# A change to a kernel

A Trainium2 kernel in raw Bass for eight cores. Each change is traced through the code before it is run; then its result is given, and at the end why.

## The inputs

From the reference program:

~~~python
kernel_name = 'mk_macaron_d1_jaxref_1024_383fa0'
~~~

The reference program's inputs, by name, type and shape, before any split over the cores:

~~~text
L0_attn_tokens: float32 [8, 2048, 1024]
L0_attn_Wq: float32 [1024, 1024]
L0_attn_bq: float32 [1024]
L0_attn_Wk: float32 [1024, 1024]
L0_attn_bk: float32 [1024]
L0_attn_Wv: float32 [1024, 1024]
L0_attn_bv: float32 [1024]
L0_attn_Wo: float32 [1024, 1024]
L0_attn_bo: float32 [1024]
L0_attn_dist_scale: float32 []
L0_attn_W1: float32 [1024, 4096]
L0_attn_b1: float32 [4096]
L0_attn_W2: float32 [4096, 1024]
L0_attn_b2: float32 [1024]
L0_attn_ln1_g: float32 [1024]
L0_attn_ln1_b: float32 [1024]
L0_attn_ln2_g: float32 [1024]
L0_attn_ln2_b: float32 [1024]
L0_ffn_Ws1: float32 [1024, 512]
L0_ffn_Ws2: float32 [512, 1024]
L0_ffn_W1: float32 [8, 1024, 512]
L0_ffn_W2: float32 [8, 512, 1024]
L0_ffn_Wr: float32 [1024, 8]
~~~

## The kernel

This version passes the check below. Parts that the changes do not touch are left out, as marked.

~~~python
import contextlib
import itertools
import numpy as np
import concourse.bass as bass
import concourse.mybir as mybir
from concourse.bass_utils import run_bass_kernel_spmd
F32 = mybir.dt.float32
BF16 = mybir.dt.bfloat16
I32 = mybir.dt.int32
AF = mybir.ActivationFunctionType
ALU = mybir.AluOpType
AX = mybir.AxisListType
T = 2048
D = 1024
NDC = 8
# ... lines 16 to 27 left out
def as8(a):
    return a.rearrange("p (c f) -> p c f", c=8)
class Once:
    def __init__(self, eng, before=None):
        self.eng = eng
        self.met = dict(before or {})
    def wait_ge(self, sem, v):
        if v > 0 and self.met.get(sem.num, 0) < v:
            self.eng.wait_ge(sem, v)
            self.met[sem.num] = v
# ... lines 38 to 57 left out
        self.up, self.logit, self.relu, self.square, self.lt = (
            one("up"), one("logit"), one("relu"), one("square"), one("lt"))
# ... lines 60 to 69 left out
        self.d_y = many("d_y", 4)
        self.d_tr = many("d_tr", 2)
        self.d_xt = many("d_xt", 4)
        self.d_xn3 = one("d_xn3")
        self.d_out = many("d_out", 4)
        self.sc, self.exp, self.pm, self.pv = one("sc"), one("exp"), one("pm"), one("pv")
        self.den, self.rec, self.at = one("den"), one("rec"), one("at")
        self.fill, self.half = one("fill"), one("half")
# ... lines 78 to 80 left out
        self.xn3, self.sq3 = one("xn3"), one("sq3")
# ... lines 82 to 86 left out
        self.w1, self.w2, self.x, self.st = many("w1", "w2", "x", "st")
        self.up, self.relu, self.hs, self.down, self.acc, self.sum = many("up", "relu", "hs", "down", "acc", "sum")
# ... lines 89 to 92 left out
class Kern:
    def __init__(self, nc, es):
        self.nc = nc
        def din(name, shape, dtype=F32):
            return nc.dram_tensor(name, shape, dtype, kind="ExternalInput").ap()
        def dint(name, shape, dtype):
            return nc.dram_tensor(name, shape, dtype, kind="Internal").ap()
# ... lines 100 to 117 left out
        self.out_d = nc.dram_tensor("out", [T, D], F32, kind="ExternalOutput").ap()
        self.wcS1 = dint("wcS1", [128, 4096], BF16)
        self.wcS2 = dint("wcS2", [128, 4096], BF16)
        self.wcWo = dint("wcWo", [2, 128, 4096], BF16)
        self.wcW1 = dint("wcW1", [8, 128, 4096], BF16)
# ... lines 123 to 128 stand in the diff
        self.KT = sb("KT", [128, 8 * T], BF16)
        self.VV = sb("VV", [128, VCOLS], BF16)
        self.QP = sb("QP", [128, 8 * 1024], BF16)
# ... lines 132 to 134 left out
        self.HT = sb("HT", [128, 8 * 512], BF16)
        self.HT3 = self.HT[:, :].rearrange("p (c t) -> p c t", c=8)
        self.H1 = sb("H1", [128, 16 * 512], BF16)
        self.Y = sb("Y", [128, 4 * D], F32)
        self.XT = sb("XT", [128, D], F32)
        self.SG = sb("SG", [128, 2 * D], BF16)
# ... lines 141 to 144 left out
        self.wr = sb("wr", [128, 72], BF16)
# ... lines 146 to 187 left out
    def bank(self, i):
        return self.PS[:, 512 * i:512 * (i + 1)]
# ... lines 190 to 207 left out
    def ytile(self, tt):
        return self.Y[:, D * tt:D * tt + D]
# ... lines 210 to 216 left out
        lo, step = vbase(j), 256 if j == 0 else 192
        return self.VV[:, lo:lo + 8 * step].rearrange("p (q c) -> p q c", c=step)[:, :, 64:step - 64]
    def v_dst(self, j, hh):
        lo, step = vbase(j), 256 if j == 0 else 192
# ... lines 221 to 225 left out
        o = 256 * (h // 2) + 128 * (h % 2)
        return self.VV[0:h, o:o + 128]
    def q_of(self, p):
# ... lines 229 to 234 stand in the diff
    def __init__(self):
        self.stat = {}
# ... lines 237 to 266 left out
class Op:
    def __init__(self, name, on, behind, rank, late):
        self.name = name
        self.on = on
        self.behind = behind
        self.rank = rank
        self.late = late
        self.missing = 0
        self.seq = 0
        self.ready = 0.0
# ... lines 277 to 282 stand in the diff
        self.heirs = {}
        self.fills = []
        self.fill_share = []
        self.bank_of = {}
# ... lines 287 to 294 left out
    def op(self, name, on, behind, rank=2, late=0.0):
        o = Op(name, dict(on), list(behind), rank, late)
        o.seq = len(self.ops)
        self.ops[name] = o
        return o
    def attention(self):
        for n in range(512):
            tb, p, uc = n // 128, (n // 16) % 8, n % 16
            g = n // 16
            if n % 2 == 0:
                behind = [("exp", n - 1)] if n else []
# ... lines 306 to 309 left out
            behind = [("scores", n - n % 2)] + ([("pv", n - 4)] if n > 3 else [])
            self.op(("exp", n), {"ACT": 1.018}, behind, 3)
            self.op(("mul", n), {"DVE": 0.69}, [("exp", n)], 3)
            behind = [("mul", n)] + ([("norm", g - 1)] if uc == 0 and g else [])
            self.op(("pv", n), {"PE": 0.431}, behind)
            if uc == 15:
                self.op(("rec", g), {"ACT": 1.93}, [("pv", n)] + ([("norm", g - 1)] if g else []), 0)
                behind = [("rec", g)] + ([("wo_row", tb - 1, 3, 1)] if p == 0 and tb else [])
                self.op(("norm", g), {"DVE": 1.41}, behind, 0)
            if tb and uc == 0:
                behind = [("scores", 16 * (g - 3) - 2), ("q_store", tb, p)]
                self.op(("q_load", g), {"SP": 0.7}, behind + ([("q_load", g - 1)] if g > 8 else []), 1, late=2.5)
    def product(self, key, mms, behind, outs, share):
        for i, (name, length, more) in enumerate(mms):
            self.fills.append((name, length, list(more) + (list(behind) if i == 0 else []), i == 0, i == len(mms) - 1,
                               key))
        for name, on, more, rank in outs:
            self.op(name, on, [mms[-1][0]] + list(more), rank)
        self.freed_by[key] = outs[-1][0]
        self.fill_share.append((len(self.fills), share))
    def products(self):
        MM = 0.2165
        either = lambda a, d: {"ACT": a, "DVE": d}
        xn2 = []
        def proj(which, p, tq):
            behind = []
            if which == "q" and p >= 4:
                behind = [("load", ("Wq1",))]
            mms = [(("proj", which, p, tq, dc), MM, ()) for dc in range(NDC)]
            if which == "k":
                outs = [(("k_out", p, tq), either(0.69, 0.75), (), 1)]
            elif tq == 0:
                more = [("scores", 16 * (p - 3) - 2)] if p >= 4 else []
                outs = [(("q_out", p, tq), either(0.69, 0.75), more, 1)]
            else:
                k = len(self.q_order) % 4
                more = [("q_store",) + self.q_order[-4]] if len(self.q_order) >= 4 else []
# ... lines 347 to 366 left out
        for dh in range(2):
            mms = [(("row", dh, p), MM, ()) for p in range(8)]
            self.product(("row", dh), mms, [("load", ("wo", 0, dh))], [(("row_out", dh), {"DVE": 0.69},
                                                                        [("row_load",)], 1)], 0)
        for j in range(3):
            self.op(("split", j), {"DVE": 0.69 if j == 2 else 1.95}, [("split", j - 1)] if j else [("row_out", 1)], 3)
            self.op(("bo", j), {"SP": 0.6}, [("split", j)] + ([("bo", j - 1)] if j else []), 3, late=3.0)
        for q in later[14:]:
            proj("q", *q)
        self.y_after = xn2[-1]
        for p in range(4, 8):
# ... lines 378 to 389 stand in the diff
                    order = [(fg, fc, lo, 256) for lo in (0, 256) for fg in (0, 1, 2) for fc in range(4)] + order[12:]
# ... lines 391 to 396 stand in the diff
                order = [(dh, tt) for dh in range(2) for tt in range(4)]
                if fh == 1:
                    order = [(dh, tt) for tt in range(4) for dh in range(2)]
                for dh, tt in order:
                    mms = []
                    for g in range(16):
                        more = [("load", ("w2", b, dh, 2 * fh + g // 8))] if g % 8 == 0 else []
                        more += self.up_outs(b, fh, g)
# ... lines 405 to 434 stand in the diff
    @staticmethod
    def up_outs(b, fh, g):
        fg, fc = 4 * fh + g // 4, g % 4
        return [("up_out", b, fg, fc, lo) for lo in ((0, 256) if fg < 3 else (0,))]
    @staticmethod
    def dn_last(b, fh):
        return ("dn", b, fh, 1, 3, 15)
    def rows(self, b):
# ... lines 443 to 449 stand in the diff
                self.op(("stat_a", what, b, tt), dv(0.69), [first], 2)
                self.op(("stat_b", what, b, tt), dv(0.99), [("stat_a", what, b, tt)], 0)
        for tt in range(4):
            self.op(("l1_center", b, tt), dv(1.28), [("stat_b", "l1", b, tt), ("load", ("ga", b))], 2)
            self.op(("rs", "l1", b, tt), sg(0.49), [("stat_b", "l1", b, tt)], 0)
            more = [("l1_out", b, tt - 1)] if tt else []
# ... lines 456 to 468 stand in the diff
            self.op(("rs", "l2", b, tt), sg(0.49), [("stat_b", "l2", b, tt)], 0)
            self.op(("z", b, tt), dv(1.28), [("rs", "l2", b, tt), ("l2_center", b, tt), ("xb", b, tt)], 2)
            self.op(("l3_neg", b, tt), dv(0.15), [("stat_b", "l3", b, tt)], 2)
# ... lines 472 to 487 stand in the diff
        for fh in range(2):
            order += [("w1", fg) for fg in range(4 * fh, 4 * fh + 4)]
            order += [("w2", dh, fq) for dh in range(2) for fq in (2 * fh, 2 * fh + 1)]
        return order + [("s1",), ("s2",)]
    def used_up(self, name):
        kind = name[0]
        if kind == "Wq1":
            return self.proj_end
# ... lines 496 to 499 left out
        if kind == "w1":
            fg = name[2]
# ... lines 502 to 505 left out
        if kind == "s1":
            lo, hi = self.moe_parts(name[1])[-1]
            return ("s1", name[1], lo, hi, 3, 7)
        lo, hi = self.moe_parts(name[1])[-1]
        return ("s2", name[1], lo, 3, 1, 3)
    def loads(self):
# ... lines 512 to 514 left out
        for i, name in enumerate(order):
            if i < 2:
                behind = []
            elif i == 2:
                behind = [("proj", "k", 3, 3, 7)]
            elif i == 3:
                behind = [("proj", "q", 3, 3, 7)]
            else:
                behind = [self.used_up(order[i - 4])]
            if i > 1:
                behind.append(("issue", order[i - 1]))
            o = self.op(("issue", name), {"POOL" if name[0] == "Wq1" else "SP": 3.2}, behind, 8)
            self.op(("load", name), {}, [("issue", name)], late=2.3)
            if name[0] in ("wo", "w1", "w2", "s1", "s2"):
                o.ready = 11.0 * (copies[name[0:1] + name[2:]] + 1) + 20.0
    def run(self):
        end, waits = {}, {}
        pe = {}
        for name, length, behind, first, final, key in self.fills:
            pe[name] = self.op(name, {"PE": length}, behind)
        for o in self.ops.values():
            o.missing = len(set(o.behind))
            for x in set(o.behind):
# ... lines 538 to 543 left out
        stream = self.fills
        banks = {6: 0.0, 7: 0.0}
        self.bank_by = {6: None, 7: None}
        state = {"f": 0, "s": 0, "v": 0, "bank": None, "wide": False, "open": False}
# ... lines 548 to 556 stand in the diff
                return 1e9
            return total[tb] + (total[tb + 1] - total[tb] - ahead) * u / 64.0 + (head if tb == 0 else 0) * (1 - u / 64.0)
        def done(o, t):
            end[o.name] = t
            for h in self.heirs.get(o.name, ()):
# ... lines 562 to 569 left out
        def start(o, e, t):
# ... lines 571 to 573 left out
            length = o.on[e]
# ... lines 575 to 584 left out
        def tensor():
# ... lines 586 to 594 left out
            if state["f"] < len(stream):
                name, length, behind, first, final, key = stream[state["f"]]
                o = pe[name]
                if not o.missing:
                    t = max(o.ready, free["PE"])
                    if first:
                        known = [(max(x, 0.0), k) for k, x in banks.items() if x is not None]
                        if known:
                            x, k = min(known)
                            state["bank"] = k
# ... lines 605 to 608 left out
                return None
            t = min(c[0] for c in cand)
            now = {c[1]: c[2] for c in cand if c[0] <= t + 1e-9}
# ... lines 612 to 618 stand in the diff
                if not o.on:
                    done(o, o.ready + o.late)
                elif "PE" not in o.on:
                    for e in o.on:
                        waiting[e].append(o)
        keys = {x[0]: x for x in stream}
        outs = {v: k for k, v in self.freed_by.items()}
        while True:
# ... lines 627 to 662 left out
            else:
                name, length, behind, first, final, key = keys[o.name]
# ... lines 665 to 685 left out
        self.no = {}
        self.out = {}
        self.grp = {}
# ... lines 689 to 692 left out
        for name, length, behind, first, final, key in self.fills:
# ... lines 694 to 751 left out
def tensor_first(K, F, S, te, w):
    def v_half(j, hh):
# ... lines 754 to 762 left out
        for dc in range(NDC):
            m = te.matmul(K.bank(6 + hh), K.xnT2(dc, 128 * j, 128), wt[:, dc, :], start=dc == 0, stop=dc == 7,
                          skip_group_check=True)
        m.then_inc(S.v_mm, 1)
    wr = as8(K.wr[:, 0:64])
    for k in range(16 + VAL):
# ... lines 769 to 799 left out
        if on(DOWN):
# ... lines 801 to 804 left out
            for dh in range(2):
                w.wait_ge(S.add, 2 * i + dh - 2)
                for fc in range(4):
                    m = te.matmul(K.bank(3 + (2 * i + dh) % 3), K.hs1(b, fc)[:, 128 * tt:128 * tt + 128],
                                  K.ws2[:, fc, 512 * dh:512 * dh + 512], start=fc == 0, stop=fc == 3,
                                  skip_group_check=True)
# ... lines 811 to 813 left out
        if k - VAL == 14:
# ... lines 815 to 817 left out
            te.matmul(K.bank(2)[0:1, 0:1], K.fm[:, 0:1], K.ones[:, 0:1], start=True, stop=True,
                      skip_group_check=True).then_inc(S.rflag, 1)
def tensor_general(K, S, G, te, w, again):
# ... lines 821 to 826 left out
    for tb in range(4):
        for ex in range(NE):
# ... lines 829 to 838 left out
            for tt in range(4):
                for dh in range(2):
                    w.wait_ge(G.acc, d - 3)
                    for fc in range(4):
                        m = te.matmul(K.bank(4 + d % 4), h[:, 512 * fc + 128 * tt:512 * fc + 128 * tt + 128],
                                      w2[:, fc, 512 * dh:512 * dh + 512], start=fc == 0, stop=fc == 3,
                                      skip_group_check=True)
# ... lines 846 to 869 left out
def tensor_main(K, F, P, S, te, w):
    wr = as8(K.wr[:, 0:64])
    for st in P.steps:
        kind = st[0]
        if kind == "scores":
            first = st[1]
            tb, p, uc = first // 128, (first // 16) % 8, first % 16
# ... lines 877 to 953 left out
        elif kind == "wo_row":
# ... lines 955 to 958 left out
            te.matmul(K.bank(P.bank_of[("wo", b, tt, dh)]), K.sel[:, 128 * dh:128 * dh + 128], K.bo6[:, :],
                      start=False, stop=True, skip_group_check=True).then_inc(S.fill, 1)
        elif kind == "up":
            b, fg, fc, lo, nn, dc = st[1:]
# ... lines 963 to 971 left out
            m = te.matmul(K.bank(P.bank_of[key])[:, 0:nn], as8(K.slot(kk))[:, dc, 128 * fc:128 * fc + 128],
                          K.HT[:, 512 * dc + lo:512 * dc + lo + nn], start=dc == 0, stop=dc == 7,
                          skip_group_check=True)
            if dc == 7:
                m.then_inc(S.fill, 1)
        elif kind == "dn":
# ... lines 978 to 989 left out
            if g == 15:
                m.then_inc(S.fill, 1)
            elif g == 7 and tt == 3:
                m.then_inc(S.half, 1)
        elif kind == "s1":
            b, lo, hi, fc, dc = st[1:]
            key = ("s1", b, lo, fc)
            kk, v = P.load_at[("s1", b)]
            if dc == 0:
                w.wait_ge(S.d_ring[kk % 4], v)
                bank_ready(S, P, w, key)
                for tt in range(hi):
                    s, v = P.tr_at[("l3", b, tt)]
# ... lines 1003 to 1009 stand in the diff
            b, lo, hi, tt, dc = st[1:]
            key = ("lg", b, lo)
# ... lines 1012 to 1018 stand in the diff
        elif kind == "s2":
            b, lo, tt, dh, fc = st[1:]
            key = ("s2", b, tt, dh)
            kk, v = P.load_at[("s2", b)]
# ... lines 1023 to 1025 left out
            hi = dict(P.moe_parts(b))[lo]
            w.wait_ge(S.sq3, P.no[("sq3", b, lo, hi, fc)])
# ... lines 1028 to 1030 left out
            if fc == 3:
                m.then_inc(S.fill, 1)
        elif kind == "flag_mm":
# ... lines 1034 to 1036 left out
            te.matmul(K.bank(P.bank_of[("flag",)])[0:1, 0:1], K.fm[:, 1:2], K.ones[:, 0:1], start=True, stop=True,
                      skip_group_check=True).then_inc(S.fill, 1)
# ... lines 1039 to 1142 left out
def vector_general(K, S, G, ve, w, again):
# ... lines 1144 to 1147 left out
    for tb in range(4):
# ... lines 1149 to 1167 left out
        for tt in range(4):
# ... lines 1169 to 1171 left out
            ve.scalar_tensor_tensor(tmp, accs[:, D * tt:D * tt + D], 0.5, tmp, ALU.mult, ALU.add).then_inc(G.sum, 1)
# ... lines 1173 to 1190 left out
    w.wait_ge(S.d_sp[6], 32)
    if p >= 4:
        w.wait_ge(S.sc, 16 * (p - 3))
# ... lines 1194 to 1199 stand in the diff
    for st in P.steps:
        kind = st[0]
        if P.where[st] != "DVE":
            continue
        if kind == "mul":
            n = st[1]
            tb, uc = n // 128, n % 16
# ... lines 1207 to 1212 left out
        elif kind == "norm":
# ... lines 1214 to 1216 left out
            if p == 0 and g:
                w.wait_ge(S.fill, P.grp[("wo", g // 8 - 1, 3, 1)])
# ... lines 1219 to 1222 left out
        elif kind == "k_out":
            p, tq = st[1:]
            key = ("k", p, tq)
            w.wait_ge(S.fill, P.grp[key])
# ... lines 1227 to 1230 left out
        elif kind == "q_out":
            p, tq = st[1:]
            key = ("q", p, tq)
            w.wait_ge(S.fill, P.grp[key])
# ... lines 1235 to 1238 left out
            else:
                dst = K.SG[:, q_stage_free(F, P, S, w, p, tq)]
            ve.tensor_scalar(dst, K.bank(P.bank_of[key]), 0.125, K.bqc[:, p:p + 1], ALU.mult, ALU.add
                             ).then_inc(copied, 1)
        elif kind == "up_out":
            b, fg, fc, lo = st[1:]
            key = ("up", b, fg, fc, lo)
            g = 4 * fg + fc
# ... lines 1247 to 1252 stand in the diff
            dh = st[1]
            xh = K.XT[0:1, 512 * dh:512 * dh + 512]
            w.wait_ge(S.fill, P.grp[("row", dh)])
            w.wait_ge(S.d_rowc, 32)
            ve.tensor_add(xh, K.bank(P.bank_of[("row", dh)])[0:1, :], xh).then_inc(copied, 1)
        elif kind == "split":
            j = st[1]
            f = K.XT[0:1, :]
            hi = K.XT[32 * j + 32:32 * j + 33, 0:512].bitcast(BF16)
            w.wait_ge(copied, P.out[("row_out", 1)][1])
            w.wait_ge(S.split, 2 * j)
            ve.tensor_copy(hi, f).then_inc(S.split, 1)
            if j < 2:
                w.wait_ge(S.split, 2 * j + 1)
                ve.tensor_sub(f, f, hi).then_inc(S.split, 1)
                w.wait_ge(S.split, 2 * j + 2)
        elif kind == "wo_out":
            b, tt, dh = st[1:]
            i = 4 * b + tt
# ... lines 1272 to 1278 stand in the diff
            b, fh, dh, tt = st[1:]
            key = ("dn", b, fh, dh, tt)
            yh = K.ytile(tt)[:, 512 * dh:512 * dh + 512]
            w.wait_ge(S.fill, P.grp[key])
            w.wait_ge(S.fin, P.no[("l1_fin", b, tt)])
            if fh:
                w.wait_ge(copied, P.out[("dn_out", b, 0, dh, tt)][1])
            ve.tensor_add(yh, K.bank(P.bank_of[key]), yh).then_inc(copied, 1)
        elif kind == "sq3":
            b, lo, hi, fc = st[1:]
            hf = K.H1[:, 512 * fc + 128 * lo:512 * fc + 128 * hi]
            w.wait_ge(S.copied["ACT"], P.out[("s1_out", b, lo, hi, fc)][1])
            ve.tensor_mul(hf, hf, hf).then_inc(S.sq3, 1)
        elif kind == "lg_out":
            b, lo, hi = st[1:]
            key = ("lg", b, lo)
            w.wait_ge(S.fill, P.grp[key])
            ve.tensor_copy(K.LT[:, 32 * b + 8 * lo:32 * b + 8 * hi], K.bank(P.bank_of[key])[:, 8 * lo:8 * hi]
                           ).then_inc(copied, 1)
# ... lines 1298 to 1304 stand in the diff
            what, b, tt = st[1:]
            if what == "l1":
                w.wait_ge(copied, P.out[("wo_out", b, tt, 0)][1])
                w.wait_ge(copied, P.out[("wo_out", b, tt, 1)][1])
# ... lines 1309 to 1311 left out
            else:
                w.wait_ge(S.z, P.no[("z", b, tt)])
# ... lines 1314 to 1317 left out
        elif kind == "l1_center":
            b, tt = st[1:]
            kk, v = P.load_at[("ga", b)]
            ga = K.slot(kk).bitcast(F32)
# ... lines 1322 to 1326 left out
        elif kind == "l1_out":
            b, tt = st[1:]
            ga = K.slot(P.load_at[("ga", b)][0]).bitcast(F32)
# ... lines 1330 to 1337 left out
            ve.scalar_tensor_tensor(K.SG[:, D * k:D * k + D], K.ytile(tt), K.small(P.small_no[("l1", b, tt)])[2],
                                    ga[:, D:2 * D], ALU.mult, ALU.add).then_inc(S.x1n, 1)
        elif kind == "l1_fin":
            b, tt = st[1:]
            w.wait_ge(S.x1n, P.no[("l1_out", b, tt)])
# ... lines 1343 to 1345 left out
        elif kind == "xb":
# ... lines 1347 to 1349 left out
            ve.tensor_add(K.xt(b, tt), K.xt(b, tt), gc[:, D:2 * D]).then_inc(S.xb, 1)
# ... lines 1351 to 1357 left out
        elif kind == "z":
# ... lines 1359 to 1361 left out
            w.wait_ge(S.xb, P.no[("xb", b, tt)])
# ... lines 1363 to 1400 left out
        sc.activation(K.stag[s], K.xs[i], AF.Identity, bias=nm or c[3], scale=rs or c[2]).then_inc(S.apply, 1)
# ... lines 1402 to 1406 left out
        sc.activation(K.v_dst(j, hh), K.v_src(hh), AF.Identity, bias=0.0, scale=1.0).then_inc(S.v_out, 1)
# ... lines 1408 to 1432 left out
def scalar_general(K, S, G, sc, w, again):
# ... lines 1434 to 1436 left out
    for tb in range(4):
# ... lines 1438 to 1443 left out
        if again:
            for tt in range(4):
# ... lines 1446 to 1456 left out
                sc.activation(K.SG[:, 0:D], tmp, AF.Identity, bias=nm, scale=rs).then_inc(G.xn, 1)
# ... lines 1458 to 1463 left out
def scalar_main(K, F, P, S, sc, w):
    copied = S.copied["ACT"]
    for st in P.steps:
        kind = st[0]
# ... lines 1468 to 1488 left out
        elif kind == "k_out":
            p, tq = st[1:]
            key = ("k", p, tq)
            w.wait_ge(S.fill, P.grp[key])
# ... lines 1493 to 1496 left out
        elif kind == "q_out":
            p, tq = st[1:]
            key = ("q", p, tq)
            w.wait_ge(S.fill, P.grp[key])
# ... lines 1501 to 1504 left out
            else:
                dst = K.SG[:, q_stage_free(F, P, S, w, p, tq)]
            sc.activation(dst, K.bank(P.bank_of[key]), AF.Identity, bias=K.bqc[:, p:p + 1], scale=0.125
                          ).then_inc(copied, 1)
        elif kind == "up_out":
            b, fg, fc, lo = st[1:]
            key = ("up", b, fg, fc, lo)
            g = 4 * fg + fc
# ... lines 1513 to 1518 stand in the diff
            b, lo, hi, fc = st[1:]
            key = ("s1", b, lo, fc)
            w.wait_ge(S.fill, P.grp[key])
            sc.activation(K.H1[:, 512 * fc + 128 * lo:512 * fc + 128 * hi],
                          K.bank(P.bank_of[key])[:, 0:128 * (hi - lo)], AF.Relu).then_inc(copied, 1)
# ... lines 1524 to 1529 left out
        elif kind == "l3_out":
# ... lines 1531 to 1534 left out
            w.wait_ge(S.neg, 32 + P.no[("l3_neg", b, tt)])
# ... lines 1536 to 1538 left out
            w.wait_ge(S.nm, 32 + P.no[st])
            w.wait_ge(S.d_tr[s], P.tr_before[("l3", b, tt)])
            sc.activation(K.SG[:, D * s:D * s + D], K.ytile(tt), AF.Identity, bias=c[3], scale=c[2]
                          ).then_inc(S.xn3, 1)
# ... lines 1543 to 1545 left out
def sync_first(K, F, S, sp, w):
    for i in range(4):
        sp.dma_start(K.xs[i], K.x0_d[128 * i:128 * i + 128, :]).then_inc(S.d_x[i], 16)
    sp.dma_start(K.ac, K.ds_d.broadcast_to([128, 1])).then_inc(S.d_cols, 16)
    sp.dma_start(K.cols, K.cols_d).then_inc(S.d_cols, 16)
    for i in range(4, 16):
        sp.dma_start(K.xs[i], K.x0_d[128 * i:128 * i + 128, :]).then_inc(S.d_x[i], 16)
    for j in range(8):
        sp.dma_start(K.wide[:, 496 * j:496 * j + 496], K.widea_d[:, 496 * j:496 * j + 496]).then_inc(S.d_wide, 16)
    sp.dma_start(K.XT[0:1, :], K.rows_d[1:2, :]).then_inc(S.d_ra, 16)
    sp.dma_start(K.GC[0:1, 0:D], K.rows_d[3:4, :]).then_inc(S.d_ra, 16)
    for k in range(16 + VAL):
        if 0 <= k - ROW2 < 16:
# ... lines 1559 to 1562 left out
            sp.dma_start(K.x1_d[128 * i:128 * i + 128, :], K.xs[i]).then_inc(S.d_sp[i % 8], 16)
        if 0 <= k - ROW2 - 1 < 16:
# ... lines 1565 to 1570 left out
            sp.dma_start_transpose(K.xnT2tile(i), K.stag[s]).then_inc(S.d_t2[s], 16)
        if k == 16:
            w.wait_ge(S.row, 1)
            sp.dma_start(K.rowc_d, K.XT[0:1, :]).then_inc(S.d_rowc, 16)
            sp.dma_start(K.GC.rearrange("p (r d) -> p r d", r=2),
                         K.rows_d[4:6, :].unsqueeze(0).broadcast_to([128, 2, D])).then_inc(S.d_gc, 16)
# ... lines 1577 to 1597 left out
def piece_free(P, S, w, name):
# ... lines 1599 to 1610 left out
    if old[0] == "ga":
        for tt in range(4):
            w.wait_ge(S.x1n, P.no[("l1_out", old[1], tt)])
    elif old[0] == "w2" and old[3] % 2 == 0:
        w.wait_ge(S.half, P.half[end])
    else:
        w.wait_ge(S.fill, P.grp[P.group_of[end]])
def sync_main(K, F, P, S, sp, w):
    copy_no = {name: i for i, name in enumerate(P.copies())}
    for st in P.steps:
        kind = st[0]
        if P.where[st] != "SP":
            continue
        if kind == "q_load":
            g = st[1]
            tb, p = g // 8, g % 8
            w.wait_ge(S.sc, 16 * (g - 3))
            w.wait_ge(S.d_qs[P.q_slot[(tb, p)]], P.qs_at[(tb, p)])
            w.wait_ge(S.d_ql, 16 * (g - 8))
            sp.dma_start(K.q_of(p), K.q_d[tb, p]).then_inc(S.d_ql, 16)
        elif kind == "q_store":
# ... lines 1632 to 1636 left out
            sp.dma_start(K.q_d[tq, p], K.SG[:, 512 * k:512 * k + 512]).then_inc(S.d_qs[k], 16)
        elif kind == "issue":
# ... lines 1639 to 1642 left out
            if name[0] == "ga":
                sp.dma_start(K.slot(k).bitcast(F32).rearrange("p (r d) -> p r d", r=2),
                             K.rows_d[0:2, :].unsqueeze(0).broadcast_to([128, 2, D])).then_inc(S.d_ring[k % 4], 16)
            else:
# ... lines 1647 to 1649 left out
                sp.dma_start(K.slot(k), src[name[2:]] if len(name) > 2 else src).then_inc(S.d_ring[k % 4], 16)
        elif kind == "row_load":
            w.wait_ge(S.d_rowc, 16)
            sp.dma_start(K.XT[0:1, :], K.rows_d[2:3, :]).then_inc(S.d_rowc, 16)
        elif kind == "bo":
            j = st[1]
            hi = K.XT[32 * j + 32:32 * j + 33, 0:512].bitcast(BF16)
            w.wait_ge(S.split, 2 * j + 1)
            for dh in range(2):
                w.wait_ge(S.d_bo[dh], 16 * j)
                sp.dma_start(K.bo6[3 * dh + j:3 * dh + j + 1, :], hi[:, 512 * dh:512 * dh + 512]
                             ).then_inc(S.d_bo[dh], 16)
        elif kind == "x1":
            b, tt = st[1:]
            i = 4 * b + tt
# ... lines 1665 to 1673 stand in the diff
            k, v = P.tr_at[("l1", b, tt)]
            w.wait_ge(S.x1n, P.no[("l1_out", b, tt)])
# ... lines 1676 to 1683 stand in the diff
        elif kind == "x1_again":
            b, tt = st[1:]
            i = 4 * b + tt
            if b == 3:
                w.wait_ge(S.sc, 512)
# ... lines 1689 to 1709 stand in the diff
            for tt in range(4):
# ... lines 1711 to 1724 stand in the diff
    po.dma_start(K.ws1, K.Ws1_d.rearrange("(c p) f -> p c f", p=128)).then_inc(S.d_ws1, 16)
    w.wait_ge(S.d_x[3], 16)
    po.dma_start(K.ws2, K.Ws2_d.rearrange("(c p) f -> p c f", p=128)).then_inc(S.d_ws2, 16)
    po.dma_start(K.sel[:, :], K.sel_d).then_inc(S.d_sel, 16)
    w.wait_ge(S.d_x[7], 16)
    for k in range(2):
        po.dma_start(as8(K.slot(k)), piece(K.Wv_d, 0, k)).then_inc(S.d_wv, 16)
    for k in range(16 + VAL):
        j = k - VAL
        if 0 <= j < 16:
# ... lines 1735 to 1737 left out
            if j >= 10:
                w.wait_ge(S.up, 16)
# ... lines 1740 to 1748 left out
        if k == ROW2 + 12:
# ... lines 1750 to 1752 left out
            po.dma_start(as8(K.slot(2)), piece(K.Wk_d, 0, 0)).then_inc(S.d_wk0, 16)
        if k == ROW2 + 16:
# ... lines 1755 to 1759 left out
            po.dma_start(as8(K.slot(3)), piece(K.Wq_d, 0, 0)).then_inc(S.d_wq0, 16)
# ... lines 1761 to 1763 left out
            po.dma_start(as8(K.HT[:, :]), piece(K.Wk_d, 0, 1)).then_inc(S.d_wk1, 16)
def pool_general(K, S, G, po, w, again):
    w1 = K.VV[:, 0:4096].rearrange("p (c f) -> p c f", c=8)
    w2 = K.VV[:, 4096:8192].rearrange("p (c f) -> p c f", c=4)
    for n in range(4 * NE):
        ex = n % NE
        w.wait_ge(G.up, 4 * n)
# ... lines 1771 to 1788 left out
def pool_main(K, F, P, S, po, w):
# ... lines 1790 to 1793 left out
    po.dma_start(as8(K.slot(4)), piece(K.Wq_d, 0, 1)).then_inc(S.d_wq1, 16)
# ... lines 1795 to 1825 left out
def settled_main(P, S, w):
    for k in range(2):
        w.wait_ge(S.d_wc[k], 16 * ((len(P.copies()) - k + 1) // 2))
        w.wait_ge(S.d_bo[k], 48)
        w.wait_ge(S.d_tr[k], P.tr_cnt[k])
# ... lines 1831 to 1839 stand in the diff
    w.wait_ge(S.d_xn3, 64)
def settled_engines(P, S, w):
    w.wait_ge(S.rt, 32)
    w.wait_ge(S.fill, P.ng)
    w.wait_ge(S.copied["DVE"], P.copies_of["DVE"])
# ... lines 1845 to 1858 left out
def whole(K, F, P, S, eng, first, general, main):
# ... lines 1860 to 1869 left out
    w.wait_ge(S.copied["DVE"], P.out[("flag_out",)][1])
# ... lines 1871 to 1882 left out
        K = Kern(nc, es)
        S = Sems(nc, es)
        F = First()
        P = Plan()
# ... lines 1887 to 1940 left out
~~~

## The check

Each version is built for the chip and then run in the instruction-level simulator with its race detector on. The run must end, and the outputs must be finite and agree with the reference within bounds. A version can fail by a data race, a semaphore race, a deadlock, NaN or inf, wrong values, a read of memory that it has not written, or a refusal by the build. The simulator fills memory that was never written with NaN and refuses most reads of bytes that still belong to an earlier tile.

## Change 1, to the kernel above

~~~diff
--- before.py
+++ after.py
@@ -123,6 +123,7 @@
         self.wcW2 = dint("wcW2", [2, 4, 128, 4096], BF16)
         self.x1_d = dint("x1sp", [T, D], F32)
         self.q_d = dint("qsp", [4, 8, 128, 512], BF16)
+        self.z_d = dint("zsp", [T, D], F32)
         self.xn3_d = dint("xn3sp", [128, NDC * T], BF16)
         self.rowc_d = dint("rowc", [1, D], F32)
         sb = lambda name, shape, dtype: es.enter_context(nc.sbuf_tensor(name, shape, dtype))
@@ -229,6 +230,12 @@
         return self.QP[:, 512 * (p % 4):512 * (p % 4) + 512]
     def eb(self, n):
         return self.EB[:, 1024 * (n % 4):1024 * (n % 4) + 1024]
+    def xn3t(self, b):
+        return self.HT[:, :] if b == 3 else self.H1[:, 4096:8192]
+    def zt(self, b, tt):
+        if b == 3:
+            return self.ytile(tt)
+        return self.H1[:, 2048:4096].bitcast(F32) if tt % 2 else self.XT[:, :]
     def xt(self, b, tt):
         return self.KT[:, 2 * D * tt:2 * D * tt + 2 * D].bitcast(F32) if b == 3 else self.XT[:, :]
 class First:
@@ -277,6 +284,8 @@
 class Plan:
     FLY = 0.12
     COPIED = 235.0
+    LIGHT = 0.5
+    WO = ((0, 0), (1, 0), (0, 1), (1, 1), (2, 0), (3, 0), (2, 1), (3, 1))
     OVER = 0.09
     def __init__(self):
         self.ops = {}
@@ -378,12 +387,13 @@
             proj("q", p, 1)
         self.proj_end = xn2[-1]
         for b in range(4):
-            for tt in range(4):
-                for dh in range(2):
-                    mms = [(("wo", b, tt, dh, p), MM, ()) for p in range(8)]
-                    mms += [(("wo_row", b, tt, dh), MM, [("bo", 2)])]
-                    self.product(("wo", b, tt, dh), mms, [("norm", 8 * b + 7), ("load", ("wo", b, dh))],
-                                 [(("wo_out", b, tt, dh), {"DVE": 0.74}, [("x1", b, tt)], 1)], b + 1)
+            for tt, dh in self.WO:
+                mms = [(("wo", b, tt, dh, p), MM, ()) for p in range(8)]
+                mms += [(("wo_row", b, tt, dh), MM, [("bo", 2)])]
+                self.product(("wo", b, tt, dh), mms, [("norm", 8 * b + 7), ("load", ("wo", b, dh))],
+                             [(("wo_out", b, tt, dh), {"DVE": 0.74}, [("x1", b, tt)], 1)], b + 1)
+            if b:
+                self.experts(b - 1, b + 1)
             for fh in range(2):
                 order = [(fg, fc, 0, 512) for fg in range(4 * fh, 4 * fh + 4) for fc in range(4)]
                 if fh == 0:
@@ -391,6 +401,10 @@
                 for fg, fc, lo, nn in order:
                     behind = [("load", ("w1", b, fg))] + [("l1_tr", b, tt) for tt in range((lo + nn) // 128)]
                     more = [self.dn_last(b, 0)] if fh else [self.proj_end] if b == 0 else []
+                    if b and fg == 1:
+                        more += [("out", b - 1, 1), ("out", b - 1, 3)]
+                    elif b and fg in (2, 3):
+                        more += [("xn3_store", b - 1)]
                     mms = [(("up", b, fg, fc, lo, nn, dc), MM * nn / 512 + 0.012 * (nn < 512), ()) for dc in range(NDC)]
                     on = either(0.69, 0.75) if nn == 512 else either(0.473, 0.45)
                     self.product(("up", b, fg, fc, lo), mms, behind, [(("up_out", b, fg, fc, lo), on, more, 1)], b + 1)
@@ -405,30 +419,34 @@
                         mms.append((("dn", b, fh, dh, tt, g), MM, more))
                     self.product(("dn", b, fh, dh, tt), mms, [], [(("dn_out", b, fh, dh, tt), {"DVE": 0.69},
                                                                    [("l1_fin", b, tt)], 1)], b + 1)
-            for lo, hi in self.moe_parts(b):
-                for fc in range(4):
-                    nn = 128 * (hi - lo)
-                    length = MM * nn / 512 + 0.012
-                    mms = [(("s1", b, lo, hi, fc, dc), length, ()) for dc in range(NDC)]
-                    self.product(("s1", b, lo, fc), mms, [("load", ("s1", b))] + [("l3_tr", b, tt) for tt in range(hi)],
-                                 [(("s1_out", b, lo, hi, fc), {"ACT": 0.39 if nn > 128 else 0.27}, (), 1)], b + 1)
-                    self.op(("sq3", b, lo, hi, fc), {"DVE": 0.29 if nn > 128 else 0.23}, [("s1_out", b, lo, hi, fc)], 1)
-                mms = [(("lg", b, lo, hi, tt, dc), 0.045, ()) for tt in range(lo, hi) for dc in range(NDC)]
-                self.product(("lg", b, lo), mms, [], [(("lg_out", b, lo, hi), {"DVE": 0.16}, (), 1)], b + 1)
-                for tt in range(lo, hi):
-                    for dh in range(2):
-                        mms = [(("s2", b, lo, tt, dh, fc), MM, [("sq3", b, lo, hi, fc)]) for fc in range(4)]
-                        more = [("router_a",)] if 4 * b + tt == 15 else []
-                        self.product(("s2", b, tt, dh), mms, [("load", ("s2", b))],
-                                     [(("moe_out", b, tt, dh), {"DVE": 0.69}, more, 1)], b + 1)
-                    i = 4 * b + tt
-                    self.op(("out", b, tt), {"SP": 1.7}, [("moe_out", b, tt, 0), ("moe_out", b, tt, 1)], 2, late=2.0)
-            self.op(("xn3_store", b), {"SP": 3.5}, [("lg", b, *self.moe_parts(b)[-1], 3, 7)], 8, late=4.0)
+        self.experts(3, 4)
         self.op(("router_a",), {"DVE": 1.3}, [("lg_out", 3, 3, 4)], 0)
         self.op(("router_exp",), {"ACT": 0.2}, [("router_a",)], 0)
         self.op(("router_b",), {"DVE": 1.6}, [("router_exp",), ("moe_out", 3, 3, 1)], 2)
         self.product(("flag",), [(("flag_mm",), 0.1, [("router_b",)])], [], [(("flag_out",), {"DVE": 0.1}, (), 0)], 4)
         self.op(("router_c",), {"DVE": 1.0}, [("flag_out",)], 3)
+    def experts(self, b, share):
+        MM = 0.2165
+        for lo, hi in self.moe_parts(b):
+            for fc in range(4):
+                nn = 128 * (hi - lo)
+                length = MM * nn / 512 + 0.012
+                mms = [(("s1", b, lo, hi, fc, dc), length, ()) for dc in range(NDC)]
+                self.product(("s1", b, lo, fc), mms, [("load", ("s1", b))] + [("l3_tr", b, tt) for tt in range(hi)],
+                             [(("s1_out", b, lo, hi, fc), {"ACT": 0.39 if nn > 128 else 0.27}, (), 1)], share)
+                self.op(("sq3", b, lo, hi, fc), {"DVE": 0.29 if nn > 128 else 0.23}, [("s1_out", b, lo, hi, fc)], 1)
+            mms = [(("lg", b, lo, hi, tt, dc), 0.045, ()) for tt in range(lo, hi) for dc in range(NDC)]
+            self.product(("lg", b, lo), mms, [], [(("lg_out", b, lo, hi), {"DVE": 0.16}, (), 1)], share)
+            for tt in range(lo, hi):
+                for dh in range(2):
+                    mms = [(("s2", b, lo, tt, dh, fc), MM, [("sq3", b, lo, hi, fc)]) for fc in range(4)]
+                    more = [("router_a",)] if 4 * b + tt == 15 else []
+                    more += [("z_load", b, tt)] if b < 3 else []
+                    self.product(("s2", b, tt, dh), mms, [("load", ("s2", b))],
+                                 [(("moe_out", b, tt, dh), {"DVE": 0.69}, more, 1)], share)
+                i = 4 * b + tt
+                self.op(("out", b, tt), {"SP": 1.7}, [("moe_out", b, tt, 0), ("moe_out", b, tt, 1)], 2, late=2.0)
+        self.op(("xn3_store", b), {"SP": 3.5}, [("l3_tr", b, 3)], 6, late=4.0)
     @staticmethod
     def moe_parts(b):
         return ((0, 2), (2, 4)) if b < 3 else ((0, 2), (2, 3), (3, 4))
@@ -443,7 +461,7 @@
         sg = lambda t: {"ACT": t}
         dv = lambda t: {"DVE": t}
         for tt in range(4):
-            behind = [self.y_after] if b == 0 else [("out", b - 1, tt)]
+            behind = [self.y_after] if b == 0 else [("z_store", b - 1, tt), ("l3_out", b - 1, tt)]
             self.op(("x1", b, tt), {"SP": 1.8}, behind + ([("x1", b, tt - 1)] if tt else []), 2, late=2.2)
         for tt in range(4):
             for what, first in (("l1", ("wo_out", b, tt, 1)), ("l2", ("dn_out", b, 1, 1, tt)), ("l3", ("z", b, tt))):
@@ -456,13 +474,13 @@
             more += [("l1_tr", b, tt - 2)] if tt > 1 else [("l3_tr", b - 1, tt + 2)] if b else [self.proj_end] + [
                 ("q_store",) + x for x in self.q_order[-4:]]
             self.op(("l1_out", b, tt), dv(1.28), [("rs", "l1", b, tt), ("l1_center", b, tt)] + more, 2)
-            more = [("lg", b - 1, 2, 4, 3, 7), ("xn3_store", b - 1)] if b else [self.proj_end]
+            more = [] if b else [self.proj_end]
             self.op(("l1_tr", b, tt), {"SP": 1.4}, [("l1_out", b, tt)] + more, 0, late=2.2)
             self.op(("l1_fin", b, tt), dv(1.28), [("l1_out", b, tt)], 15)
             if b == 3:
                 self.op(("x1_again", b, tt), {"SP": 1.8}, [("scores", 510)], 25, late=4.0)
             else:
-                more = [("z", b, tt - 1)] if tt else [("z", b - 1, 3)] if b else [("bo", 2)]
+                more = [("z", b, tt - 1)] if tt else [("out", b - 1, 2)] if b else [("bo", 2)]
                 self.op(("x1_again", b, tt), {"SP": 1.8}, more, 10, late=4.0)
             self.op(("xb", b, tt), dv(1.22), [("x1_again", b, tt)], 6)
             self.op(("l2_center", b, tt), dv(1.28), [("stat_b", "l2", b, tt)], 2)
@@ -472,16 +490,22 @@
             more = [("l3_out", b, tt - 1)] if tt else []
             more += [("l3_tr", b, tt - 2)] if tt > 1 else [("l1_tr", b, tt + 2)]
             self.op(("l3_out", b, tt), sg(2.26), [("l3_neg", b, tt)] + more, 2)
-            self.op(("l3_tr", b, tt), {"SP": 1.3}, [("l3_out", b, tt), ("up", b, 7, 3, 0, 512, 7)], 0, late=2.2)
+            self.op(("l3_tr", b, tt), {"SP": 1.3}, [("l3_out", b, tt), self.dn_last(b, 1) if b < 3 else ("up", b, 7, 3, 0, 512, 7)],
+                    0, late=2.2)
+            if b < 3:
+                self.op(("z_store", b, tt), {"SP": 1.7}, [("z", b, tt)], 1, late=2.0)
+                more = [("z", b, 3)] if tt == 0 else [self.dn_last(b, 1)] if tt == 1 else [("out", b, tt - 2)]
+                self.op(("z_load", b, tt), {"SP": 1.8}, [("z_store", b, tt)] + more, 3, late=2.2)
     def chunks(self):
         out = [("Wq1",)]
         for tb in range(4):
             out += [("wo", tb, 0), ("wo", tb, 1), ("ga", tb)]
+            if tb:
+                out += [("s1", tb - 1), ("s2", tb - 1)]
             for fh in range(2):
                 out += [("w1", tb, fg) for fg in range(4 * fh, 4 * fh + 4)]
                 out += [("w2", tb, dh, fq) for dh in range(2) for fq in (2 * fh, 2 * fh + 1)]
-            out += [("s1", tb), ("s2", tb)]
-        return out
+        return out + [("s1", 3), ("s2", 3)]
     @staticmethod
     def copies():
         order = [("wo", 0), ("wo", 1)]
@@ -548,9 +572,11 @@
         self.freed = {}
         pend = {}
         total = [0] * 6
+        light = ("wo", "wo_row", "s1", "lg", "s2")
+        weight = list(itertools.accumulate((self.LIGHT if x[0][0] in light else 1.0 for x in stream), initial=0.0))
         for k, (upto, share) in enumerate(self.fill_share):
-            total[share + 1] = upto
-        head, ahead = 40, 60
+            total[share + 1] = weight[upto]
+        head, ahead = 0, 60
         def due(pairs):
             tb, u = divmod(pairs, 64)
             if tb >= 4:
@@ -612,7 +638,7 @@
             if 0 in now:
                 return t, now[0]
             if 1 in now and 2 in now:
-                return t, now[1] if due(state["s"] // 2) <= state["f"] else now[2]
+                return t, now[1] if due(state["s"] // 2) <= weight[state["f"]] else now[2]
             return t, now.get(1) or now[2]
         for o in list(self.ops.values()):
             if not o.missing:
@@ -1003,7 +1029,7 @@
                     w.wait_ge(S.d_tr[s], v)
             c, nn = 512 * dc + 128 * lo, 128 * (hi - lo)
             m = te.matmul(K.bank(P.bank_of[key])[:, 0:nn], as8(K.slot(kk))[:, dc, 128 * fc:128 * fc + 128],
-                          K.HT[:, c:c + nn], start=dc == 0, stop=dc == 7, skip_group_check=True)
+                          K.xn3t(b)[:, c:c + nn], start=dc == 0, stop=dc == 7, skip_group_check=True)
             if dc == 7:
                 m.then_inc(S.fill, 1)
         elif kind == "lg":
@@ -1012,7 +1038,7 @@
             if tt == lo and dc == 0:
                 bank_ready(S, P, w, key)
             c = 512 * dc + 128 * tt
-            m = te.matmul(K.bank(P.bank_of[key])[:, 8 * tt:8 * tt + 8], K.HT[:, c:c + 128], wr[:, dc, :],
+            m = te.matmul(K.bank(P.bank_of[key])[:, 8 * tt:8 * tt + 8], K.xn3t(b)[:, c:c + 128], wr[:, dc, :],
                           start=dc == 0, stop=dc == 7, skip_group_check=True)
             if tt == hi - 1 and dc == 7:
                 m.then_inc(S.fill, 1)
@@ -1194,6 +1220,12 @@
 def k_place_free(S, w):
     w.wait_ge(S.d_cols, 32)
     w.wait_ge(S.down, 32)
+def inner_free(S, w, b, fg):
+    if b and fg == 1:
+        w.wait_ge(S.d_out[1], 32 * b)
+        w.wait_ge(S.d_out[3], 32 * b)
+    elif b and fg in (2, 3):
+        w.wait_ge(S.d_xn3, 16 * b)
 def vector_main(K, F, P, S, ve, w):
     gb, gc = K.GB, K.GC
     copied = S.copied["DVE"]
@@ -1247,6 +1279,7 @@
             nn = 512 if fg >= 3 else 256
             o = 512 * (g % 16) + lo
             w.wait_ge(S.fill, P.grp[key])
+            inner_free(S, w, b, fg)
             ve.tensor_scalar(K.H1[:, o:o + nn], K.bank(P.bank_of[key])[:, 0:nn], K.b1c[:, g:g + 1], 0.0, ALU.add,
                              ALU.max).then_inc(copied, 1)
         elif kind == "row_out":
@@ -1272,7 +1305,7 @@
             key = ("wo", b, tt, dh)
             yh = K.ytile(tt)[:, 512 * dh:512 * dh + 512]
             w.wait_ge(S.fill, P.grp[key])
-            w.wait_ge(S.d_y[tt], 16 * (b + 1))
+            w.wait_ge(S.d_y[tt], 32 * b + 16)
             ve.scalar_tensor_tensor(yh, yh, K.rs2[:, i:i + 1], K.bank(P.bank_of[key]), ALU.mult, ALU.add
                                     ).then_inc(copied, 1)
         elif kind == "dn_out":
@@ -1298,7 +1331,9 @@
         elif kind == "moe_out":
             b, tt, dh = st[1:]
             key = ("s2", b, tt, dh)
-            yh = K.ytile(tt)[:, 512 * dh:512 * dh + 512]
+            yh = K.zt(b, tt)[:, 512 * dh:512 * dh + 512]
+            if b < 3:
+                w.wait_ge(S.d_out[tt], 32 * b + 16)
             w.wait_ge(S.fill, P.grp[key])
             ve.scalar_tensor_tensor(yh, K.bank(P.bank_of[key]), 0.5, yh, ALU.mult, ALU.add).then_inc(copied, 1)
         elif kind == "stat_a":
@@ -1513,6 +1548,7 @@
             nn = 512 if fg >= 3 else 256
             o = 512 * (g % 16) + lo
             w.wait_ge(S.fill, P.grp[key])
+            inner_free(S, w, b, fg)
             sc.activation(K.H1[:, o:o + nn], K.bank(P.bank_of[key])[:, 0:nn], AF.Relu, bias=K.b1c[:, g:g + 1],
                           scale=1.0).then_inc(copied, 1)
         elif kind == "s1_out":
@@ -1665,9 +1701,9 @@
             if b == 0:
                 w.wait_ge(S.fill, P.grp[("q", 7, 3)])
             else:
-                w.wait_ge(S.d_out[tt], 16 * b)
+                w.wait_ge(S.xn3, P.no[("l3_out", b - 1, tt)])
             w.wait_ge(S.d_sp[i % 8], 16 * (i // 8 + 1))
-            w.wait_ge(S.d_y[tt], 16 * b)
+            w.wait_ge(S.d_y[tt], 32 * b)
             sp.dma_start(K.ytile(tt), K.x1_d[128 * i:128 * i + 128, :]).then_inc(S.d_y[tt], 16)
         elif kind == "l1_tr":
             b, tt = st[1:]
@@ -1676,8 +1712,7 @@
             if b == 0:
                 w.wait_ge(S.fill, P.grp[("q", 7, 1)])
             else:
-                w.wait_ge(S.fill, P.grp[("lg", b - 1, 2)])
-                w.wait_ge(S.d_xn3, 16 * b)
+                w.wait_ge(S.fill, P.grp[("up", b - 1, 7, 3, 0)])
             w.wait_ge(S.d_tr[k], v - 16)
             sp.dma_start_transpose(K.HT3[:, :, 128 * tt:128 * tt + 128], K.SG[:, D * k:D * k + D]
                                    ).then_inc(S.d_tr[k], 16)
@@ -1689,21 +1724,41 @@
             elif i == 0:
                 w.wait_ge(S.d_bo[0], 48)
                 w.wait_ge(S.d_bo[1], 48)
+            elif tt == 0:
+                w.wait_ge(S.d_out[2], 32 * b)
             else:
-                w.wait_ge(S.z, P.no[("z", (i - 1) // 4, (i - 1) % 4)])
+                w.wait_ge(S.z, P.no[("z", b, tt - 1)])
             k = tt if b == 3 else 0
             if b < 3:
                 w.wait_ge(S.d_xt[0], 16 * i)
             elif tt == 0:
                 w.wait_ge(S.d_xt[0], 192)
             sp.dma_start(K.xt(b, tt), K.x1_d[128 * i:128 * i + 128, :]).then_inc(S.d_xt[k], 16)
+        elif kind == "z_store":
+            b, tt = st[1:]
+            i = 4 * b + tt
+            w.wait_ge(S.z, P.no[("z", b, tt)])
+            w.wait_ge(S.d_y[tt], 32 * b + 16)
+            sp.dma_start(K.z_d[128 * i:128 * i + 128, :], K.ytile(tt)).then_inc(S.d_y[tt], 16)
+        elif kind == "z_load":
+            b, tt = st[1:]
+            i = 4 * b + tt
+            w.wait_ge(S.d_y[tt], 32 * b + 32)
+            w.wait_ge(S.d_out[tt], 32 * b)
+            if tt == 0:
+                w.wait_ge(S.z, P.no[("z", b, 3)])
+            elif tt == 1:
+                w.wait_ge(S.fill, P.grp[("dn", b, 1, 1, 3)])
+            else:
+                w.wait_ge(S.d_out[tt - 2], 32 * b + 32)
+            sp.dma_start(K.zt(b, tt), K.z_d[128 * i:128 * i + 128, :]).then_inc(S.d_out[tt], 16)
         elif kind == "l3_tr":
             b, tt = st[1:]
             k, v = P.tr_at[("l3", b, tt)]
             w.wait_ge(S.xn3, P.no[("l3_out", b, tt)])
-            w.wait_ge(S.fill, P.grp[("up", b, 7, 3, 0)])
+            w.wait_ge(S.fill, P.grp[("dn", b, 1, 1, 3) if b < 3 else ("up", b, 7, 3, 0)])
             w.wait_ge(S.d_tr[k], v - 16)
-            sp.dma_start_transpose(K.HT3[:, :, 128 * tt:128 * tt + 128], K.SG[:, D * k:D * k + D]
+            sp.dma_start_transpose(as8(K.xn3t(b))[:, :, 128 * tt:128 * tt + 128], K.SG[:, D * k:D * k + D]
                                    ).then_inc(S.d_tr[k], 16)
         elif kind == "xn3_store":
             b = st[1]
@@ -1711,14 +1766,14 @@
                 k, v = P.tr_at[("l3", b, tt)]
                 w.wait_ge(S.d_tr[k], v)
             w.wait_ge(S.d_xn3, 16 * b)
-            sp.dma_start(as8(K.xn3_d)[:, :, 512 * b:512 * b + 512], K.HT3).then_inc(S.d_xn3, 16)
+            sp.dma_start(as8(K.xn3_d)[:, :, 512 * b:512 * b + 512], as8(K.xn3t(b))).then_inc(S.d_xn3, 16)
         elif kind == "out":
             b, tt = st[1:]
             i = 4 * b + tt
             for dh in range(2):
                 w.wait_ge(S.copied["DVE"], P.out[("moe_out", b, tt, dh)][1])
-            w.wait_ge(S.d_out[tt], 16 * b)
-            sp.dma_start(K.out_d[128 * i:128 * i + 128, :], K.ytile(tt)).then_inc(S.d_out[tt], 16)
+            w.wait_ge(S.d_out[tt], 32 * b + 16 if b < 3 else 96)
+            sp.dma_start(K.out_d[128 * i:128 * i + 128, :], K.zt(b, tt)).then_inc(S.d_out[tt], 16)
 def pool_first(K, F, S, po, w):
     po.dma_start(K.id[:, :], K.ident_d).then_inc(S.d_id, 16)
     po.dma_start(K.wr[:, 0:64], K.Wr_d).then_inc(S.d_wr, 16)
@@ -1831,9 +1886,9 @@
     for k in range(4):
         w.wait_ge(S.d_ring[k], P.ring_cnt[k])
         w.wait_ge(S.d_qs[k], 16 * P.qs_loads(k))
-        w.wait_ge(S.d_y[k], 64)
+        w.wait_ge(S.d_y[k], 112)
         w.wait_ge(S.d_xt[k], 208 if k == 0 else 16)
-        w.wait_ge(S.d_out[k], 64)
+        w.wait_ge(S.d_out[k], 112)
     w.wait_ge(S.d_ql, 16 * 24)
     w.wait_ge(S.d_wq1, 16)
     w.wait_ge(S.d_rowc, 32)
~~~

### Trace

1. The diff in order.
 - `z_d` is new Internal DRAM, [2048, 1024] F32.
 - `xn3t(b)` is HT for b=3, else H1 columns 4096:8192. `zt(b, tt)` is Y for b=3, else H1 2048:4096 as F32 (odd tt) or XT (even tt).
 - Plan gets `LIGHT`, the `WO` order, and `experts(b-1)` after the wo products of b.
 - `up_out` gets planned and real waits through `inner_free`.
 - `x1`, `l1_tr`, `x1_again`, `l3_tr`, `xn3_store` and `out` change their waits. `z_store` and `z_load` are new SP DMAs on `d_y[tt]` and `d_out[tt]`.
 - `chunks` moves s1/s2 of b-1 behind ga of b. `due` is measured in weights.
 - `s1`, `lg` and `moe_out` read or write through the new views. The settle totals become 112.

2. Shapes. H1 has 16*512 = 8192 BF16 columns. Columns 4096:8192 split by `as8` into [128, 8, 512], so `[:, :, 128*tt:...]` is [128, 8, 128], the shape that HT3 gave. H1 2048:4096 is 2048 BF16, which bitcast to 1024 F32 and start at byte 4096, aligned. XT is [128, 1024] F32. No SBUF tensor is added. `moe_out` has PSUM as one input and SBUF as the other, as before, and all operands span 128 partitions from 0.

3. Count `d_y[tt]`. For b=0, `x1` waits 0 and makes 16; `wo_out` waits 16; `z_store` waits 32*0+16 and makes 32. For b=1, `x1` waits 32 and makes 48; `wo_out` waits 48; `z_store` makes 64. For b=3, `x1` waits 96 and makes 112, with no store after it. The settle value 112 agrees. Every increment waits for the previous total, so no value can be met by another DMA's partial counts, the hazard the Trainium skill describes for two DMAs in flight on one semaphore.

4. Count `d_out[tt]`. For b=0, `z_load` makes 16, `moe_out` waits 16, `out` waits 16 and makes 32. For b=2: `z_load` waits 64 and makes 80, `out` waits 80 and makes 96. For b=3, `out` waits 96 and makes 112. Settled at 112; consistent.

5. Does `x1(b)` overwrite Y while block b-1 still needs it? Readers of the z rows are `z_store`, `stat_a` and `stat_b` for l3, and `l3_out`. `w.wait_ge(S.d_y[tt], 32 * b)` includes the store's 16, and `S.xn3` at `P.no[("l3_out", b - 1, tt)]` covers ACT, which itself waits on `l3_neg`, behind the DVE statistics. `moe_out` of b-1 now writes `zt`, not Y. No writer or reader of Y is left over.

6. Is XT shared safely between `x1_again` and the even z tiles? For b=1: `x1_again` tt=1..3 waits z(1, tt-1), so z(1,3) is the last reader of the residual. `z_load(1,0)` waits `S.z` at z(1,3). Then `moe_out(1,0,*)`, then `out(1,0)` making 64. `z_load(1,2)` waits `d_out[0] >= 32*1+32` = 64. `x1_again(2,0)` waits `d_out[2] >= 64`, which is `out(1,2)` complete. For b=3, `xt` is in KT, so XT is not written there and the old `d_xt[0]` 192 is still twelve loads. In block 0, i=0 keeps its `d_bo` waits for the split rows. XT is closed on both sides.

7. H1 2048:4096 (fg%4 == 1). `z_load(b,1)` waits `dn(b,1,1,3)`, the last down group, and the Trainium skill says matmuls complete in program order, so all earlier dn reads are done; those waited for the `up_out` writes. `z_load(b,3)` waits `d_out[1]` at 32b+32. The next writer is `up_out(b+1, fg=1)`, where `inner_free` waits `d_out[1]` and `d_out[3]` at 32(b+1): both outs landed. For fg=5, DVE or ACT has no direct wait, but the up_out needs the first half's dn reads done (`more` has `dn_last(b, 0)`, and the printed first-half dn consumes fg=1). The real wait for that reuse is `up_out`'s own `fill` wait, whose group follows those dn reads on PE, and was needed before too.

8. H1 4096:8192. `l3_tr(b<3)` waits for `dn(b,1,1,3)`, so the activations there are consumed. Readers are s1 and lg on PE, and the `xn3_store` DMA. `up_out(b+1, fg 2 or 3)` waits its own `fill`, later on PE than experts(b) because experts(b) precedes up(b+1) in the stream, and `d_xn3 >= 16*(b+1)` for the DMA. Closed by `elif b and fg in (2, 3)`.

9. H1 0:2048 has `s1_out`, `sq3`, and s2 reads. It does not overlap the two regions above. `up_out(b+1, fg=0)` has no new wait; its fill value follows all s2 groups of b on PE, and those waited for `sq3`. Ordered through PE.

10. HT. `l1_tr(b)` drops the `lg` and `d_xn3` waits and takes `up(b-1,7,3,0)`. With xn3 elsewhere for b<3, HT's only readers are up matmuls, and that group is the last of them. For b=3 the transpose goes into HT after `up(3,7,3,0)`, and HT then holds xn3 for the router and store. Nothing remains that needs the removed waits. All these transposes issue from SP, one stream.

11. Deadlock: does each real wait have a planned edge before it? `z_load` has `z_store`, z(b,3), `dn_last` or `out(tt-2)`; its `d_out[tt]` at 32b is implied, since z(b,0) needs `x1_again(b,0)`, planned behind `out(b-1,2)`, and dn of b needs fg=1, behind outs 1 and 3. `moe_out` has `z_load` in the plan, and the kernel's wait sits in `moe_out` too. An up bank held by a stalled `up_out` waits for stores of block b-1 on SP, and the s2 groups behind those stores are earlier in the PE stream. No cycle appears.

12. Ring. Around b: w2(b-1,1,3), wo(b,0), wo(b,1), ga, s1(b-1), s2(b-1), w1. s1 reuses that w2's slot, s2 reuses wo(b,0), w1 fg 0 reuses wo(b,1), fg 1 waits ga's `l1_out`. ga's l1 needs nothing on PE later than wo(b), which is ahead of experts. `used_up` for s1 and s2 names mms that `experts` still creates. The left-out `wo` branch is not shown; (3,dh) is still last for each dh, and (3,1) ends the order for `norm`.

13. Plan arithmetic. `accumulate(..., initial=0.0)` gives len+1 entries, so `weight[upto]` and `weight[state["f"]]` are in range. Shares rise from 0 to 4, and experts(b-1) carries share b+1. `itertools` is imported. `up_out`'s `more` is a fresh list each trip.

14. Left out: the small statistics slots and their reuse waits, and bank_ready. Statistics of l1(b) can now come close to l3(b-1); the printed lines do not show a break.

15. Weighing. No fault was found in counts, ordering or shapes. The riskiest new access is the z tile and xn3 sharing H1 with the next block's activations, closed by `inner_free` on both DVE and ACT. The forecast is that the version passes, with the hidden statistics slots as remaining doubt.

Verdict before the run: it passes the check (chance of passing: 79 in 100).

### Result

The version deadlocked.

~~~text
DeadlockException: Deadlock detected!
simulate(): machine quiescent with 5 timeline(s) still parked — deadlock:
  Core 0: SP waits for an instruction of its own.
  The program has branches, so an instruction said to be still to come may never run.
  Core 0: SP is stuck at I-858 (EventSemaphore, just before kernel.py:1736): d_xt0 (Sem194) is 160 and must be >= 192. SP I-859 (DMACopy, kernel.py:1736) would add 16, but comes 1 instruction after this wait, on the same engine; 2 more instructions would add to it.
  Core 0: DVE is stuck at I-18384 (EventSemaphore, just before kernel.py:1385): d_xt0 (Sem194) is 160 and must be >= 208. SP I-859 (DMACopy, kernel.py:1736) would add 16, but comes 1 instruction after I-858, where SP is stuck; 2 more instructions would add to it.
  Core 0: PE is stuck at I-11064 (EventSemaphore, just before kernel.py:978): d_ring2 (Sem178) is 240 and must be >= 256. SP I-869 (DMACopy, kernel.py:1686) would add 16, but comes 11 instructions after I-858, where SP is stuck; 5 more instructions would add to it.
  Core 0: ACT is stuck at I-22831 (EventSemaphore, just before kernel.py:1418): agg (Sem149) is 63 and must be >= 64. DVE I-18399 (BNStatsAggregate, kernel.py:1071) would add 1, but comes 15 instructions after I-18384, where DVE is stuck; 16 more instructions would add to it.
  Core 0: PL is stuck at I-23837 (EventSemaphore, just before kernel.py:1926): fd (Sem213) is 204 and must be >= 255. DVE I-18387 (TensorTensor, kernel.py:1319) would add 1, but comes 3 instructions after I-18384, where DVE is stuck; 50 more instructions would add to it.
~~~

## Trying a fix

SP is stuck before `x1_again`'s DMA. Only its branch `b == 3`, `tt == 0` waits for `d_xt[0]` at 192, twelve loads; at 160 only ten were issued. The two missing are `x1_again` (2, 2) and (2, 3), which come later on SP: the two further adders in the message. The plan puts (3, 0) behind `("scores", 510)` alone, so it can overtake them. The change likely set this off by moving block 2's experts behind block 3's wo products. DVE's 208 is likely `xb` (3, 0), waiting for that thirteenth load; the other engines wait downstream. The plan must carry the edge from (2, 3) to (3, 0). Dropping the 192 wait would instead break the shared count. The other printed new waits have planned or stream-order predecessors.

~~~diff
--- before.py
+++ after.py
@@ -479,5 +479,6 @@
             self.op(("l1_fin", b, tt), dv(1.28), [("l1_out", b, tt)], 15)
             if b == 3:
-                self.op(("x1_again", b, tt), {"SP": 1.8}, [("scores", 510)], 25, late=4.0)
+                more = [("x1_again", 2, 3)] if tt == 0 else []
+                self.op(("x1_again", b, tt), {"SP": 1.8}, [("scores", 510)] + more, 25, late=4.0)
             else:
                 more = [("z", b, tt - 1)] if tt else [("out", b - 1, 2)] if b else [("bo", 2)]
~~~

With the edge, all twelve loads of blocks 0 to 2 precede (3, 0) on SP, so 192 is reachable and the thirteenth load makes 208. Load (2, 3) depends only on block 2's z chain, so no planned cycle arises, and no count or buffer changes. The remaining risk is a second fault behind this one, in the left-out statistics slots or their reuse waits, now that blocks overlap more. Chance of passing: 80 in 100.

The patched version passed the check.

The run confirms that the added edge cures the deadlock; it was not run on a chip. The 192 wait already forced this order, so no overlap is given up. The move blamed for setting the fault off was not tested alone. Another place to mend is `xn3_store`: it waits for all four `l3_tr`, but since change 1 its only planned edge is `[("l3_tr", b, 3)]`, which leaves (b, 2) to timing and rank. The sentence above that the other printed new waits have planned or stream-order predecessors was too wide: `out` (3, 2) now waits for `d_out[2]` at 96, which needs `out` (2, 2) earlier on SP, and no printed planned edge orders those two.

## Why change 1 failed

SP executes its stream in planned order, so a wait placed ahead of its own increments is never met. Before the change timing protected this order: block 2's `experts` closed share 3. That share, `total[4]`, now ends at `dn` of block 2, so with `ahead = 60` roughly its last four groups are likely outstanding at the last scores. A chip would hang too: the Trainium skill's page on hangs lists unsatisfiable waits.

The trace in hindsight. Step 6 closed the access with "the old `d_xt[0]` 192 is still twelve loads". The total was right, but that the twelve loads stand earlier on SP was assumed. Step 11 asked whether each real wait has a planned edge, tested `z_load`, `moe_out` and `up_out`, and concluded "No cycle appears" without testing this wait.

Step 13 checked index ranges and that the shares rise, which was right. It did not ask what it does to timing that share 3 now has block 1's experts inside it and ends at `dn` of block 2. In the passing kernel block 2's experts, 64 s1 + 32 lg + 32 s2 = 128 fills, closed that share. They are more than `ahead`, which likely left `z` of block 2 time to finish before scores 510; the schedules were not printed. The missing edge was missing there too. Step 15's "No fault was found in counts, ordering or shapes" was therefore false on ordering.

To carry over. When a change moves work in a planned schedule, match every emitted wait, unchanged ones included, with a planned dependency on the instructions that raise its count. Where the order rests only on timing, recompute that timing.
